# A change to a kernel

A Trainium2 kernel in raw Bass. Each change is traced through the code before it is run; then its result is given, and at the end why.

## The inputs

From the reference program:

~~~python
kernel_name = 'mk_adaln_d1_jaxref_r4_c5a041'
~~~

The reference program's inputs, by name, type and shape:

~~~text
L0_attn_x: float32 [16, 512, 256]
L0_attn_ln1_w: float32 [256]
L0_attn_ln1_b: float32 [256]
L0_attn_ln2_w: float32 [256]
L0_attn_ln2_b: float32 [256]
L0_attn_m1_W_in: float32 [1024, 256]
L0_attn_m1_conv_w: float32 [512, 4]
L0_attn_m1_conv_b: float32 [512]
L0_attn_m1_W_xp: float32 [144, 512]
L0_attn_m1_W_dt: float32 [512, 16]
L0_attn_m1_dt_b: float32 [512]
L0_attn_m1_A_log: float32 [512, 64]
L0_attn_m1_D: float32 [512]
L0_attn_m1_W_out: float32 [256, 512]
L0_attn_m2_W_in: float32 [1024, 256]
L0_attn_m2_conv_w: float32 [512, 4]
L0_attn_m2_conv_b: float32 [512]
L0_attn_m2_W_xp: float32 [144, 512]
L0_attn_m2_W_dt: float32 [512, 16]
L0_attn_m2_dt_b: float32 [512]
L0_attn_m2_A_log: float32 [512, 64]
L0_attn_m2_D: float32 [512]
L0_attn_m2_W_out: float32 [256, 512]
L0_ffn_w1_w: float32 [1024, 256]
L0_ffn_w1_s: float32 [1024]
L0_ffn_w2_w: float32 [1024, 256]
L0_ffn_w2_s: float32 [1024]
L0_ffn_h1_w: float32 [1024, 1024]
L0_ffn_h1_s: float32 [1024]
L0_ffn_h2_w: float32 [1024, 1024]
L0_ffn_h2_s: float32 [1024]
L0_ffn_w3_w: float32 [256, 1024]
L0_ffn_w3_s: float32 [256]
L0_c: float32 [16, 256]
L0_wmod: float32 [256, 1536]
~~~

## The kernel

This version passes the check below. Parts that the changes do not touch are left out, as marked.

~~~python
from contextlib import ExitStack
import concourse.bass as bass
from concourse import mybir
F32 = mybir.dt.float32
F32R = mybir.dt.float32r
ALU = mybir.AluOpType
ACT = mybir.ActivationFunctionType
P = 128
BATCH, T, D = 16, 512, 256
E = 2 * D
N = 64
RANK = D // 16
HID = 1024
TAPS = 4
EPS = 1e-5
EC = E // P
DC = D // P
HC = HID // P
TT = T // P
PAD = TAPS - 1
UNITS = 2 * N
HALVES = 2 * UNITS
DECAY_RING, STATE_RING, ROW_RING = 3, 7, 2
KIND_PARTS = {
    "pre": ("next",),
    "first": ("o0", "p1", "next"),
    "mid": ("early", "o0", "late", "p1", "next"),
    "last": ("early", "o0", "late", "p1"),
    "tail": ("early", "late"),
}
SCAN_PARTS = ("first", "mid", "last")
FOLDS = ((50, 0), (90, 0), (94, 1))
P1_AT, X_AT, NEXT_AT = 6, 66, 81
O1_AT, MIX_AT, N_AT, H_AT, O0_AT, G_AT, W_AT = 2, 13, 24, 46, 78, 83, 117
GAP_F, GAP_HG = 8, (4, 4)
GAPS = {"p1": (2, 1, 2), "next": (2, 1, 2)}
def projection_steps(part, s):
    gap_x, gap_d, gap_z = GAPS[part]
    pe = [(s, part, "T0", 1), (s + 1, part, "T1", 1)]
    act = [(s, part, "T0", 1), (s + 1, part, "T1", 1)]
    dve = []
    for m in range(EC):
        pe.append((s + 2 + gap_x * m, part, f"X{m}", 1))
        act.append((s + 2 + gap_x * m, part, f"X{m}", 1))
        dve += [(s + 3 + gap_x * m + i, part, f"conv{m}{i}", TAPS // 2) for i in range(2)]
    s += 6 + gap_x * (EC - 1)
    act.append((s, part, "xc", 1))
    pe += [(s + 1, part, "BC", 0), (s + 2, part, "BC", 1)]
    act.append((s + 2, part, "BC", 2))
    dve.append((s + 3, part, "BC", 2))
    pe += [(s + 4, part, "L", 0), (s + 5, part, "L", 1)]
    act.append((s + 5, part, "L", 1))
    for m in range(EC):
# ... lines 54 to 65 left out
def norm_steps(part, name, s):
    dve = [(s, part, name + "_stats", TT), (s + 1, part, name + "_aggr", TT), (s + 3, part, name + "_norm", 4 + TT),
           (s + 5, part, name + "_scale", 1), (s + 6, part, name + "_shift", 1)]
    return [(s + 2, part, name + "_rstd", 2)], dve
def side_steps():
# ... lines 71 to 75 left out
    dve += [(MIX_AT + i, "early", f"mix{i}", 1) for i in range(3)]
    for k in range(DC):
        pe_q.append((N_AT + k, "early", f"N{k}", 1))
        act.append((N_AT + k, "early", f"N{k}", 1))
# ... lines 80 to 86 left out
    for kind, part, s, gap in (("H", "early", H_AT, GAP_HG[0]), ("G", "late", G_AT, GAP_HG[1])):
# ... lines 88 to 112 left out
PE_P, PE_Q, ACT_SIDE, DVE_SIDE = side_steps()
PE_STEPS = sorted([(*x, "p") for x in PE_P] + [(*x, "q") for x in PE_Q], key=lambda x: x[0])
def chunks():
    order = ([("early", "O1", "O1b")] + [("early", f"F{c}", f"F{4 * c + 3}") for c in range(4)]
             + [("early", f"H{m}", f"H{m}") for m in range(HC)] + [("o0", "O0", "O0b")]
             + [("late", f"G{m}", f"G{m}") for m in range(HC)] + [("late", "W0", "W1"), ("late", "W1", "W1")])
    read = {x[1:3]: x[0] for x in PE_Q}
    return [(0 if i < 2 else read[order[i - 2][0], order[i - 2][2]] + 1, *c) for i, c in enumerate(order)]
CHUNKS = chunks()
class At:
    def __init__(self, b, kind):
        self.b, self.kind = b, kind
    def has(self, part):
        return part in KIND_PARTS[self.kind]
class Signal:
    def __init__(self, sem, steps, by=1):
        self.sem, self.by = sem, by
        self.steps = steps
        self.total = {k: sum(n for _, part, _, n in steps if part in parts) for k, parts in KIND_PARTS.items()}
    def before(self, at):
        t = self.total
        ahead = {"pre": 0, "first": t["pre"], "mid": t["pre"] + t["first"],
                 "last": t["pre"] + t["first"] + (BATCH - 2) * t["mid"]}
        ahead["tail"] = ahead["last"] + t["last"]
        if at.kind == "mid":
            return (at.b - 1) * (t["mid"] * self.by) + ahead["mid"] * self.by
        return ahead[at.kind] * self.by
    def done(self, at, part, name, k=None):
        count = 0
        for _, p, n, ops in self.steps:
            if p not in KIND_PARTS[at.kind]:
                continue
            if (p, n) == (part, name) and ops:
                return self.before(at) + self.by * (count + (ops if k is None else k + 1))
            count += ops
        raise KeyError((part, name))
def adaln_kernel(nc, x, win, wxp, wdt, wout, f1, h1, h2, w3, cols, rows, c_t, wmod, consts, out):
    ctx = ExitStack()
    with ctx:
        def sb(name, shape, dt=F32):
            return ctx.enter_context(nc.sbuf_tensor(name, shape, dt))
        def sem(name):
            return ctx.enter_context(nc.semaphore(name))
        mod_dram = nc.dram_tensor("mod_rows", (BATCH, 6, D), F32, kind="Internal").ap()
        xn_dram = nc.dram_tensor("xn_rows", (BATCH, T, D), F32, kind="Internal").ap()
# ... lines 158 to 169 left out
        consts_sb = sb("consts_sb", [P, 2 * P + N])
        ident, anti = consts_sb[:, 0:P], consts_sb[:, P:2 * P]
        onehot = sb("onehot", [P, N], F32R)
        eps, one = sb("eps", [P, 1]), sb("one", [P, 1])
        mod_p = sb("mod_p", [P, 2, D])
        mod_q = sb("mod_q", [P, 4, D])
        wp_sb = sb("wp_sb", [P, EC, DC, P])
        wq_sb = sb("wq_sb", [P, 2, 1024])
        decay = sb("decay", [P, DECAY_RING, 2, T])
        state = sb("state", [P, STATE_RING, 2, T])
        rows_sp = sb("rows_sp", [P, ROW_RING, 2, T])
        dt_sb = [sb(f"dt{d}", [P, EC, T]) for d in range(2)]
        xc_sb = [sb(f"xc{d}", [P, EC, T]) for d in range(2)]
        sz_sb = [sb(f"sz{d}", [P, EC, T]) for d in range(2)]
        u_pad = [sb(f"u{d}", [P, EC, PAD + T + 1]) for d in range(2)]
        u_sb = [u[:, :, PAD:PAD + T] for u in u_pad]
        b_parts = [sb(f"b_parts{d}", [P, T], F32R) for d in range(2)]
        c_parts = [sb(f"c_parts{d}", [P, T], F32R) for d in range(2)]
        xa = sb("xa", [P, TT, D])
        x_t = sb("x_t", [P, DC, T])
        o_sb = sb("o_sb", [P, TT, D])
        xn_q = sb("xn_q", [P, TT, D])
        x_q = sb("x_q", [P, TT, D])
        n_t = xn_q[:].rearrange("p a d -> p (a d)").rearrange("p (k t) -> p k t", k=DC)
        hid1 = sb("hid1", [P, HC, T])
        hid2 = sb("hid2", [P, HC, T])
        stats = sb("stats", [P, 2, TT, 6])
        mv = sb("mv", [P, 2, TT, 2])
        ln_v = sb("ln_v", [P, 2, TT])
        rstd = sb("rstd", [P, 2, TT])
        newton = sb("newton", [P, 2, TT])
        wdt_sb = [sz[0:RANK, 1, :] for sz in sz_sb]
        dt_low = [sz[0:RANK, 0, :] for sz in sz_sb]
        wmod_sb = hid1[:, 0:6, :].rearrange("p (k a) t -> p k (a t)", k=DC)
        silu_c = sb("silu_c", [P, DC, BATCH])
        mod_sb = hid2[0:BATCH, 0:3, :].rearrange("p a t -> p (a t)")
        mod_a = hid2[0:BATCH, 3:6, :].rearrange("p a t -> p (a t)")
        y_ps = [ctx.enter_context(nc.psum_tensor(f"y_ps{c}", [P, T], F32)) for c in range(EC)]
        rows_ps = ctx.enter_context(nc.psum_tensor("rows_ps", [P, 2, T], F32))
        p_ps = ctx.enter_context(nc.psum_tensor("p_ps", [P, T], F32))
        q_ps = ctx.enter_context(nc.psum_tensor("q_ps", [P, T], F32))
        loaded = sem("loaded")
        setup_act, setup_dve, setup_pe, mod_stored = (sem(n) for n in ("setup_act", "setup_dve", "setup_pe",
                                                                       "mod_stored"))
        passed = sem("passed")
        rows_spread, rows_copied, decayed, driven, scanned, was_read, summed = (
            sem(n) for n in ("rows_spread", "rows_copied", "decayed", "driven", "scanned", "was_read", "summed"))
        pe_p = Signal(sem("pe_p"), PE_P)
        pe_q = Signal(sem("pe_q"), PE_Q)
        act_side = Signal(sem("act_side"), ACT_SIDE)
        dve_side = Signal(sem("dve_side"), DVE_SIDE)
        x_in = Signal(sem("x_in"), [(0, "next", "x", 1)], 16)
        modp_in = Signal(sem("modp_in"), [(0, "next", "modp", 1)], 16)
        xn_out = Signal(sem("xn_out"), [(0, "next", "xn", 1)], 16)
        q_in = Signal(sem("q_in"), [(0, "early", "q", 3)], 16)
        out_stored = Signal(sem("out_stored"), [(0, "late", "out", 1)], 16)
        wp_in = Signal(sem("wp_in"), [(0, "p1", "w0", 1), (1, "p1", "w1", 1), (2, "next", "w0", 1),
                                      (3, "next", "w1", 1)], 16)
        wdt_in = Signal(sem("wdt_in"), [(0, "p1", "wdt", 1), (1, "next", "wdt", 1)], 16)
        mid_slot = {(part, name): (i + 1) % 2 for i, (_, part, name, _) in enumerate(CHUNKS)}
        def chunk_slot(at, part, name):
            if at.kind == "first":
                return 0
            if at.kind == "tail" and part == "late":
                return 1 - mid_slot[part, name]
            return mid_slot[part, name]
        class ChunkSignal:
            def __init__(self):
                self.sems = [sem("wq_in0"), sem("wq_in1")]
            def counts(self, kind):
                at = At(None, kind)
                n = [0, 0]
                for _, part, name, _ in CHUNKS:
                    if at.has(part):
                        n[chunk_slot(at, part, name)] += 1
                return n
            def loaded(self, at, part, name):
                slot, count = chunk_slot(at, part, name), 0
                for _, p, nm, _ in CHUNKS:
                    if at.has(p) and chunk_slot(at, p, nm) == slot:
                        count += 1
                    if (p, nm) == (part, name):
                        break
                first, mid, last = (self.counts(k)[slot] for k in ("first", "mid", "last"))
                if at.kind == "mid":
                    return (at.b - 1) * (16 * mid) + 16 * (first + count)
                ahead = {"first": 0, "last": first + (BATCH - 2) * mid,
                         "tail": first + (BATCH - 2) * mid + last}[at.kind]
                return 16 * (ahead + count)
        wq_in = ChunkSignal()
        folded = {2 * u + h for u, h in FOLDS}
        reads = [(kind, q) for q in range(HALVES) for kind in (("read", "fold") if q - 2 in folded else ("read",))]
        sums = [q for q in range(HALVES) if q not in folded]
        def of_body(at, per_body, index):
            return at.b * per_body + index
        def read_done(at, kind, q):
            back, q = divmod(q, HALVES)
            return of_body(at, len(reads), back * len(reads) + reads.index((kind, q)) + 1) + 2 * ROW_RING
        def slot_free(at, q):
            last = last_user(q, STATE_RING)
            back, last = divmod(last, HALVES)
            if last in folded:
                return was_read, read_done(at, "fold", last + 2 + back * HALVES)
            return summed, of_body(at, len(sums), back * len(sums) + sums.index(last) + 1) + STATE_RING
        def last_user(q, ring):
            if q >= ring:
                return q - ring
            return max(r for r in range(HALVES) if r % ring == q) - HALVES
        def chunk_view(at, part, name):
            w = wq_sb[:, chunk_slot(at, part, name), :]
            if name[0] in "OW":
                return w.rearrange("p (k n) -> p k n", k=4)
            if name[0] == "F":
                return w.rearrange("p (m w k n) -> p m w k n", m=2, w=2, k=DC)
            return w.rearrange("p (k n) -> p k n", k=HC)
        def bodies(eng, body):
            body(At(-1, "pre"))
            body(At(0, "first"))
            with eng.Fori(1, BATCH - 1) as b:
                body(At(b, "mid"))
            body(At(BATCH - 1, "last"))
            body(At(BATCH, "tail"))
        def last_unit(at):
            return UNITS if at.kind in SCAN_PARTS else 128
        block = ctx.enter_context(nc.Block())
        @block.sync
        def _(sp):
            sp.sem_inc(out_stored.sem, 16)
            sp.dma_start(cols_sb[:], cols).then_inc(loaded, 16)
            sp.dma_start(rows_sb[:], rows.partition_broadcast(P)).then_inc(loaded, 16)
            sp.dma_start(consts_sb[:], consts).then_inc(loaded, 16)
            sp.dma_start(wxp_sb[:], wxp).then_inc(loaded, 16)
            sp.dma_start(silu_c[:], c_t).then_inc(loaded, 16)
            sp.dma_start(wmod_sb, wmod).then_inc(loaded, 16)
            sp.wait_ge(setup_dve, 14)
            sp.dma_start(mod_dram.rearrange("b s d -> b (s d)"), mod_sb).then_inc(mod_stored, 16)
            sp.wait_ge(mod_stored, 16)
            def wait(s, value):
                sp.wait_ge(s, value)
                sp.sem_inc(passed, 1)
            def rows_of(t, b):
                return t[bass.ds(b, 1)].rearrange("a (tt p) d -> p (a tt) d", p=P)
            def load_wp(at, part, c):
                d = 1 if part == "p1" else 0
                if c == 0:
                    if at.kind != "pre":
                        wait(pe_p.sem, pe_p.before(at) if part == "p1" else pe_p.done(at, "p1", "Z3"))
                else:
                    wait(pe_p.sem, pe_p.done(at, part, "X3"))
                sp.dma_start(wp_sb[:], win[d, c]).then_inc(wp_in.sem, 16)
            def load_wdt(at, part):
                d = 1 if part == "p1" else 0
                wait(dve_side.sem, dve_side.done(at, part, "conv31"))
                sp.dma_start(wdt_sb[d], wdt[:, d, :]).then_inc(wdt_in.sem, 16)
            def load_chunk(at, i):
                _, part, name, _ = CHUNKS[i]
                here = [c for c in CHUNKS if at.has(c[1])]
                slot = chunk_slot(at, part, name)
                same = [c for c in here if chunk_slot(at, c[1], c[2]) == slot]
                j = [c[1:3] for c in same].index((part, name))
                if j:
                    wait(pe_q.sem, pe_q.done(at, same[j - 1][1], same[j - 1][3]))
                elif at.kind != "first":
                    wait(pe_q.sem, pe_q.before(at))
                kind, n = name[0], int(name[1:])
                src = {"O": lambda: wout[n], "F": lambda: f1[n], "H": lambda: h1[n],
                       "G": lambda: h2[n], "W": lambda: w3[n]}[kind]()
                sp.dma_start(wq_sb[:, slot, :], src).then_inc(wq_in.sems[slot], 16)
            def load_next(at):
                if at.kind != "pre":
                    wait(pe_p.sem, pe_p.done(at, "p1", "T1"))
                    wait(xn_out.sem, xn_out.before(at))
                    wait(dve_side.sem, dve_side.before(at))
                nxt = at.b + 1
                sp.dma_start(xa[:], rows_of(x, nxt)).then_inc(x_in.sem, 16)
                sp.dma_start(mod_p[:], mod_dram[bass.ds(nxt, 1), 0:2, :].rearrange("a s d -> (a s) d")
                             .partition_broadcast(P)).then_inc(modp_in.sem, 16)
            def store_xn(at):
                wait(dve_side.sem, dve_side.done(at, "next", "h_shift"))
                sp.dma_start(rows_of(xn_dram, at.b + 1), xa[:]).then_inc(xn_out.sem, 16)
            def load_previous(at):
                wait(out_stored.sem, out_stored.before(at) + 16)
                wait(xn_out.sem, xn_out.before(at))
                prev = at.b - 1
                sp.dma_start(xn_q[:], rows_of(xn_dram, prev)).then_inc(q_in.sem, 16)
                sp.dma_start(x_q[:], rows_of(x, prev)).then_inc(q_in.sem, 16)
                sp.dma_start(mod_q[:], mod_dram[bass.ds(prev, 1), 2:6, :].rearrange("a s d -> (a s) d")
                             .partition_broadcast(P)).then_inc(q_in.sem, 16)
            def store_out(at):
                wait(dve_side.sem, dve_side.done(at, "late", "W1"))
                sp.dma_start(rows_of(out, at.b - 1), x_q[:]).then_inc(out_stored.sem, 16)
            def body(at):
                if at.has("early"):
                    load_previous(at)
                for unit in range(UNITS):
                    for i, c in enumerate(CHUNKS):
                        if c[0] == unit and at.has(c[1]):
                            load_chunk(at, i)
                    if unit == max(P1_AT - 5, 0) and at.has("p1"):
                        load_wp(at, "p1", 0)
                    if unit == P1_AT + 3 + 3 * GAPS["p1"][0] and at.has("p1"):
                        load_wp(at, "p1", 1)
                    if unit == P1_AT + 5 + 3 * GAPS["p1"][0] and at.has("p1"):
                        load_wdt(at, "p1")
                    if unit == X_AT - 8 and at.has("next"):
                        load_next(at)
                    if unit == NEXT_AT - 5 and at.has("next"):
                        load_wp(at, "next", 0)
                    if unit == NEXT_AT - 1 and at.has("next"):
                        store_xn(at)
                    if unit == NEXT_AT + 3 + 3 * GAPS["next"][0] and at.has("next"):
                        load_wp(at, "next", 1)
                    if unit == NEXT_AT + 5 + 3 * GAPS["next"][0] and at.has("next"):
                        load_wdt(at, "next")
                    if unit == W_AT + 8 and at.has("late"):
                        store_out(at)
            bodies(sp, body)
            wait(out_stored.sem, 16 * BATCH + 16)
            wait(xn_out.sem, 16 * BATCH)
        @block.tensor
        def _(pe):
            pe.sem_inc(summed, STATE_RING)
            pe.wait_ge(loaded, 16 * 6)
            pe.wait_ge(setup_act, 1)
            for j in range(3):
                for k in range(DC):
                    mm = pe.matmul(y_ps[j][0:BATCH, :], silu_c[:, k, :], wmod_sb[:, k, j * T:(j + 1) * T],
                                   start=(k == 0), stop=(k == DC - 1))
            mm.then_inc(setup_pe, 1)
            pe.wait_ge(setup_dve, 14)
            pe.wait_ge(setup_act, 4)
            def bank_free(at, stream, part, name):
                steps = [s for s in (PE_P if stream == "p" else PE_Q) if at.has(s[1]) and s[3]]
                j = [s[1:3] for s in steps].index((part, name))
                if j:
# ... lines 405 to 413 left out
            def project(at, part, name, quarter):
# ... lines 415 to 417 left out
                if name[0] == "T":
# ... lines 419 to 424 left out
                    for tt in range(TT):
                        at_t = TT - 1 - tt if d else tt
                        mm = pe.matmul(p_ps[:, at_t * P:(at_t + 1) * P], xa[:, tt, k * P:(k + 1) * P],
                                       anti if d else ident, start=True, stop=True)
                elif name[0] in "XZ":
# ... lines 430 to 432 left out
                    if name == "X0":
                        pe.wait_ge(act_side.sem, act_side.done(at, part, "T1"))
                    for k in range(DC):
                        mm = pe.matmul(p_ps[:], wp_sb[:, m, k, :], x_t[:, k, :], start=(k == 0), stop=(k == DC - 1))
                elif name in ("BC", "L"):
                    if name == "BC" and quarter == 0:
                        pe.wait_ge(act_side.sem, act_side.done(at, part, "xc"))
                    for k in range(2 * quarter, 2 * quarter + 2):
# ... lines 441 to 453 left out
            def network(at, part, name, quarter):
# ... lines 455 to 457 left out
                if kind == "O":
                    d, half = int(n[0]), "ab".index(n[1])
                    if half == 0 and quarter == 0:
                        pe.wait_ge(dve_side.sem, dve_side.done(at, part, f"gate{d}"))
                        pe.wait_ge(wq_in.sems[chunk_slot(at, part, f"O{d}")], wq_in.loaded(at, part, f"O{d}"))
                    w = chunk_view(at, part, f"O{d}")
                    for k in range(EC):
# ... lines 465 to 467 left out
                elif kind == "N":
                    k = int(n)
                    if k == 0:
                        pe.wait_ge(dve_side.sem, dve_side.done(at, part, "n_shift"))
                    for tt in range(TT):
                        mm = pe.matmul(q_ps[:, tt * P:(tt + 1) * P], o_sb[:, tt, k * P:(k + 1) * P], ident,
                                       start=True, stop=True)
                elif kind == "F":
# ... lines 476 to 479 left out
                    if j % 4 == 0:
                        pe.wait_ge(wq_in.sems[chunk_slot(at, part, f"F{j // 4}")], wq_in.loaded(at, part, f"F{j // 4}"))
                    w = chunk_view(at, part, f"F{j // 4}")
                    for k in range(DC):
                        mm = pe.matmul(q_ps[:], w[:, m % 2, which, k, :], n_t[:, k, :], start=(k == 0), stop=(k == DC - 1))
                elif kind in "HG":
                    m, src = int(n), (hid1 if kind == "H" else hid2)
                    if quarter == 0:
                        if m == 0 and kind == "H":
                            pe.wait_ge(dve_side.sem, dve_side.done(at, part, "glu3"))
                        if m == 0 and kind == "G":
                            pe.wait_ge(act_side.sem, act_side.done(at, "early", "gelu1"))
                        pe.wait_ge(wq_in.sems[chunk_slot(at, part, name)], wq_in.loaded(at, part, name))
                    w = chunk_view(at, part, name)
                    for k in range(2 * quarter, 2 * quarter + 2):
                        mm = pe.matmul(q_ps[:], w[:, k, :], src[:, k, :], start=(k == 0), stop=(k == HC - 1))
                else:
                    i = int(n)
                    if i == 0 and quarter == 0:
                        pe.wait_ge(act_side.sem, act_side.done(at, part, "gelu3"))
                        for name in ("W0", "W1"):
                            pe.wait_ge(wq_in.sems[chunk_slot(at, part, name)], wq_in.loaded(at, part, name))
                    ws = [chunk_view(at, part, "W0"), chunk_view(at, part, "W1")]
                    r, tt = quarter // 2, 2 * i + quarter // 2
# ... lines 504 to 506 left out
                return mm
            def side(at, unit):
                for s, part, name, n, stream in PE_STEPS:
                    if s != unit or not at.has(part):
                        continue
                    first = min(x[0] for x in PE_STEPS if x[1:3] == (part, name))
                    mm = (project if stream == "p" else network)(at, part, name, s - first)
                    if n:
                        mm.then_inc((pe_p if stream == "p" else pe_q).sem, 1)
            def spread(at, unit):
                d, n = unit // N, unit % N
                if n == 0:
                    if d:
                        pe.wait_ge(dve_side.sem, dve_side.done(at, "p1", "BC"))
                    else:
                        pe.wait_ge(dve_side.sem, dve_side.before(at))
                pe.wait_ge(rows_copied, of_body(at, UNITS, unit) + 1)
                w = onehot[:, n:n + 1].to_broadcast([P, P])
                pe.matmul(rows_ps[:, 0, :], w, b_parts[d][:], start=True, stop=True)
                pe.matmul(rows_ps[:, 1, :], w, c_parts[d][:], start=True, stop=True).then_inc(rows_spread, 1)
            def accumulate(at, q):
                at_q = q % HALVES
                if at_q in folded:
                    return
                unit, h = at_q // 2, at_q % 2
                d, n = unit // N, unit % N
                if n == 0 and h == 0:
                    if d:
                        pe.wait_ge(dve_side.sem, dve_side.done(at, "o0", "Y0", EC - 1))
                    elif at.kind != "first":
                        pe.wait_ge(dve_side.sem, dve_side.done(at, "early", "Y1", EC - 1))
                pe.wait_ge(was_read, read_done(at, "fold" if at_q - 2 in folded else "read", q))
                for j in range(2):
                    mm = pe.matmul(y_ps[2 * h + j][:], ident, state[:, at_q % STATE_RING, j, :],
                                   start=(n == 0), stop=(n == N - 1))
                mm.then_inc(summed, 1)
            def body(at):
                scans = at.kind in SCAN_PARTS
                if scans:
                    spread(at, 0)
                for unit in range(UNITS):
                    behind = (2 * unit - 2, 2 * unit - 1) if unit or at.kind in ("mid", "last", "tail") else ()
                    if unit == 0:
                        for q in behind:
                            accumulate(at, q)
                    if scans and unit + 1 < UNITS:
                        spread(at, unit + 1)
                    side(at, unit)
                    if scans and unit:
                        for q in behind:
                            accumulate(at, q)
            bodies(pe, body)
        @block.scalar
        def _(act):
            act.sem_inc(rows_copied, 1)
            act.wait_ge(loaded, 16 * 6)
            act.activation(silu_c[:], silu_c[:], ACT.Silu).then_inc(setup_act, 1)
            act.activation(onehot[:], consts_sb[:, 2 * P:2 * P + N], ACT.Copy).then_inc(setup_act, 1)
            act.activation(a_neg, a_neg, ACT.Exp).then_inc(setup_act, 1)
            act.wait_ge(setup_act, 3)
            act.activation(a_neg, a_neg, ACT.Copy, scale=-1.0).then_inc(setup_act, 1)
            act.wait_ge(setup_act, 4)
            act.wait_ge(setup_dve, 14)
            def side(at, unit):
                for s, part, name, _ in ACT_SIDE:
                    if s == unit and at.has(part):
                        step(at, part, name)
            def step(at, part, name):
                done = act_side.sem
                def after_pe(signal):
                    act.wait_ge(signal.sem, signal.done(at, part, name))
                if name.endswith("rstd"):
                    i = 0 if part == "next" else 1
                    act.wait_ge(dve_side.sem, dve_side.done(at, part, name[0] + "_aggr"))
                    act.activation(ln_v[:, i, :], mv[:, i, :, 1], ACT.Ln, bias=eps[:]).then_inc(done, 1)
                    act.wait_ge(done, act_side.done(at, part, name, 0))
                    act.activation(rstd[:, i, :], ln_v[:, i, :], ACT.Exp, scale=-0.5).then_inc(done, 1)
                elif part in ("p1", "next"):
                    d = 1 if part == "p1" else 0
                    kind, m = name[0], (int(name[1]) if name[1:].isdigit() else 0)
                    if kind == "T":
                        after_pe(pe_p)
                        act.activation(x_t[:, m, :], p_ps[:], ACT.Copy).then_inc(done, 1)
                    elif kind == "X":
                        after_pe(pe_p)
                        if m == 0 and at.kind != "pre":
                            act.wait_ge(driven, of_body(at, HALVES, 0 if d else 2 * N) + 1)
                            if d == 0:
                                act.wait_ge(pe_q.sem, pe_q.done(at, "o0", "O0b"))
# ... lines 596 to 598 left out
                    elif name == "xc":
                        act.wait_ge(dve_side.sem, dve_side.done(at, part, "conv31"))
                        act.activation(xc_sb[d][:], xc_sb[d][:], ACT.Silu).then_inc(done, 1)
                    elif name == "BC":
                        after_pe(pe_p)
                        if at.kind != "pre" and not (d and at.kind == "first"):
                            act.wait_ge(rows_spread, of_body(at, UNITS, 0 if d else N))
                        act.activation(b_parts[d][0:N, :], p_ps[0:N, :], ACT.Copy).then_inc(done, 1)
                        act.activation(c_parts[d][N:P, :], p_ps[N:P, :], ACT.Copy).then_inc(done, 1)
# ... lines 608 to 610 left out
                    elif kind == "D":
                        after_pe(pe_p)
                        if m == 0 and at.kind != "pre" and not (d and at.kind == "first"):
                            act.wait_ge(decayed, of_body(at, HALVES, 0 if d else 2 * N))
                        act.activation(dt_sb[d][:, m, :], p_ps[:], ACT.Identity, bias=dt_b[:, d, m:m + 1]).then_inc(done, 1)
                    elif name == "abs":
# ... lines 617 to 633 left out
                    else:
                        act.wait_ge(done, act_side.done(at, part, "Z3"))
                        act.activation(sz_sb[d][:], sz_sb[d][:], ACT.Silu).then_inc(done, 1)
                elif name[0] == "N":
                    after_pe(pe_q)
                    act.activation(n_t[:, int(name[1]), :], q_ps[:], ACT.Copy).then_inc(done, 1)
                elif name[0] == "F":
                    after_pe(pe_q)
                    j = int(name[1:])
                    act.activation((hid2 if j % 2 else hid1)[:, j // 2, :], q_ps[:], ACT.Identity,
                                   scale=scales[:, j % 2, j // 2:j // 2 + 1]).then_inc(done, 1)
                elif name in ("silu0", "silu1"):
                    i = int(name[4])
                    act.wait_ge(done, act_side.done(at, part, f"F{HC * (i + 1) - 1}"))
                    h = hid1[:, 4 * i:4 * i + 4, :]
                    act.activation(h, h, ACT.Silu).then_inc(done, 1)
                elif name[0] in "HG":
                    after_pe(pe_q)
                    m, s = int(name[1]), 2 if name[0] == "H" else 3
                    if name == "H0":
                        act.wait_ge(dve_side.sem, dve_side.done(at, part, "glu3"))
                    act.activation((hid2 if s == 2 else hid1)[:, m, :], q_ps[:], ACT.Identity,
                                   scale=scales[:, s, m:m + 1]).then_inc(done, 1)
                elif name.startswith("gelu"):
                    i = int(name[4])
                    act.wait_ge(done, act_side.done(at, part, f"{'HG'[i // 2]}{4 * (i % 2) + 3}"))
                    h = (hid2 if i < 2 else hid1)[:, 4 * (i % 2):4 * (i % 2) + 4, :]
                    act.activation(h, h, ACT.Gelu).then_inc(done, 1)
                else:
                    after_pe(pe_q)
                    i = "ab".index(name[2])
                    if i == 0 and at.kind != "first":
                        act.wait_ge(pe_q.sem, pe_q.done(at, "early", "N1"))
                    act.activation(o_sb[:, 2 * i:2 * i + 2, :], q_ps[:].rearrange("p (a n) -> p a n", a=2),
                                   ACT.Copy).then_inc(done, 1)
            def copy_rows(at, unit):
                act.wait_ge(rows_spread, of_body(at, UNITS, unit + 1))
                act.wait_ge(was_read, read_done(at, "read", 2 * (unit - ROW_RING) + 1))
                act.activation(rows_sp[:, unit % ROW_RING], rows_ps[:], ACT.Copy).then_inc(rows_copied, 1)
            def decays(at, unit):
                d, n = unit // N, unit % N
                if n == 0:
                    if d:
                        act.wait_ge(dve_side.sem, dve_side.done(at, "p1", "dt"))
                    else:
                        act.wait_ge(dve_side.sem, dve_side.before(at))
                for h in range(2):
                    q = 2 * unit + h
                    act.wait_ge(scanned, of_body(at, HALVES, last_user(q, DECAY_RING) + 1) + DECAY_RING)
                    for j in range(2):
                        c = 2 * h + j
                        ins = act.activation(decay[:, q % DECAY_RING, j, 1:T], dt_sb[d][:, c, 1:T], ACT.Exp,
                                             scale=a_neg[:, d, c, n:n + 1])
                    ins.then_inc(decayed, 1)
            def body(at):
                for unit in range(UNITS):
                    if at.kind in SCAN_PARTS:
                        copy_rows(at, unit)
                        decays(at, unit)
                    side(at, unit)
            bodies(act, body)
        @block.vector
        def _(dve):
            made = [0]
            def setup(ins):
                made[0] += 1
                ins.then_inc(setup_dve, 1)
                dve.wait_ge(setup_dve, made[0])
            dve.sem_inc(scanned, DECAY_RING)
            dve.sem_inc(driven, 1)
            setup(dve.memset(eps[:], EPS))
            setup(dve.memset(one[:], 1.0))
            setup(dve.memset(decay[:, :, :, 0:1], 0.0))
            for u in u_pad:
                setup(dve.memset(u[:, :, 0:PAD], 0.0))
            dve.wait_ge(loaded, 16 * 6)
            dve.wait_ge(setup_pe, 1)
            seg = mod_sb.rearrange("p (s d) -> p s d", s=6)
            seg_a = mod_a.rearrange("p (s d) -> p s d", s=6)
            for j in range(3):
                setup(dve.tensor_copy(mod_sb[:, j * T:(j + 1) * T], y_ps[j][0:BATCH, :]))
            for s in (1, 4):
                setup(dve.tensor_scalar(seg[:, s, :], seg[:, s, :], 1.0, None, ALU.add))
            g, ga = seg[:, 2:6:3, :], seg_a[:, 2:6:3, :]
            setup(dve.scalar_tensor_tensor(ga, g, -1.0, g, ALU.mult, ALU.max))
            setup(dve.tensor_scalar(ga, ga, 0.25, None, ALU.max))
            setup(dve.tensor_scalar(g, g, 0.0, 2.0, ALU.is_ge, ALU.mult))
            setup(dve.scalar_tensor_tensor(g, g, -1.0, ga, ALU.add, ALU.mult))
            def side(at, unit):
                for s, part, name, n in DVE_SIDE:
                    if s == unit and at.has(part):
                        step(at, part, name, n)
            def step(at, part, name, n_ops):
                k = [0]
                def emit(ins, settle=False):
                    ins.then_inc(dve_side.sem, 1)
                    k[0] += 1
                    if settle:
                        dve.wait_ge(dve_side.sem, dve_side.done(at, part, name, k[0] - 1))
                def over_tiles(row):
                    return row.unsqueeze(1).to_broadcast([P, TT, D])
                if name in ("Y0", "Y1"):
                    d = int(name[1])
                    dve.wait_ge(summed, of_body(at, len(sums), sums.index(2 * N) if d == 0 else 0) + STATE_RING)
                    for c in range(EC):
                        emit(dve.scalar_tensor_tensor(xc_sb[d][:, c, :], xc_sb[d][:, c, :], d_skip[:, d, c:c + 1],
# ... lines 740 to 750 left out
                elif name[1:2] == "_":
                    kind = name[0]
                    src, dst, scale, shift = {
                        "o": (o_sb, o_sb, ln2w, ln2b), "n": (x_q, o_sb, mod_q[:, 2, :], mod_q[:, 1, :]),
                        "x": (xa, xa, mod_p[:, 1, :], mod_p[:, 0, :]), "h": (xa, xa, ln1w, ln1b)}[kind]
                    i = 0 if part == "next" else 1
                    if name[2:] == "stats":
                        if kind == "x":
                            dve.wait_ge(x_in.sem, x_in.done(at, "next", "x"))
                        for tt in range(TT):
                            emit(dve.bn_stats(stats[:, i, tt, :], src[:, tt, :]), tt == TT - 1)
                    elif name[2:] == "aggr":
                        dve.sem_inc(passed, 1)
                        for tt in range(TT):
                            emit(dve.bn_aggr(mv[:, i, tt, :], stats[:, i, tt, :]), tt == TT - 1)
                    elif name[2:] == "norm":
                        dve.wait_ge(act_side.sem, act_side.done(at, part, kind + "_rstd"))
                        v, r, t = mv[:, i, :, 1], rstd[:, i, :], newton[:, i, :]
                        emit(dve.scalar_tensor_tensor(t, v, EPS, r, ALU.add, ALU.mult), True)
                        emit(dve.tensor_tensor(t, t, r, ALU.mult), True)
                        emit(dve.tensor_scalar(t, t, -0.5, 1.5, ALU.mult, ALU.add), True)
                        emit(dve.tensor_tensor(r, r, t, ALU.mult), True)
                        for tt in range(TT):
                            emit(dve.tensor_scalar(dst[:, tt, :], src[:, tt, :], mv[:, i, tt, 0:1],
                                                   rstd[:, i, tt:tt + 1], ALU.subtract, ALU.mult), tt == TT - 1)
                    elif name[2:] == "scale":
                        if kind == "x":
# ... lines 778 to 834 left out
            def drive(at, q):
                unit, h = q // 2, q % 2
                d = unit // N
                if q == 0:
                    dve.wait_ge(dve_side.sem, dve_side.before(at))
                elif q == 2 * N:
                    dve.wait_ge(dve_side.sem, dve_side.done(at, "p1", "u"))
                if h == 0:
                    dve.wait_ge(rows_copied, of_body(at, UNITS, unit + 1) + 1)
                dve.wait_ge(*slot_free(at, q))
                dve.tensor_tensor(state[:, q % STATE_RING], u_sb[d][:, 2 * h:2 * h + 2, :],
                                  rows_sp[:, unit % ROW_RING, 0, :].unsqueeze(1).to_broadcast([P, 2, T]), ALU.mult).then_inc(driven, 1)
            def scan(at, q):
                dve.wait_ge(decayed, of_body(at, HALVES, q + 1))
                dve.wait_ge(driven, of_body(at, HALVES, q + 1) + 1)
                flat = state[:, q % STATE_RING].rearrange("p j t -> p (j t)")
                dve.tensor_tensor_scan(flat, decay[:, q % DECAY_RING].rearrange("p j t -> p (j t)"), flat, 0.0,
                                       ALU.mult, ALU.add).then_inc(scanned, 1)
            def body(at):
                scans = at.kind in SCAN_PARTS
                if scans:
                    drive(at, 0)
                for unit in range(UNITS):
                    if scans:
                        for q in (2 * unit, 2 * unit + 1):
                            if q + 1 < HALVES:
                                drive(at, q + 1)
                            scan(at, q)
                    side(at, unit)
            bodies(dve, body)
        @block.gpsimd
        def _(pool):
            pool.sem_inc(was_read, 2 * ROW_RING)
            def body(at):
                if at.kind not in SCAN_PARTS:
                    return
                for kind, q in reads:
                    unit = q // 2
                    slot, before = state[:, q % STATE_RING], state[:, (q - 2) % STATE_RING]
                    if kind == "fold":
                        pool.wait_ge(was_read, read_done(at, "read", q))
                        pool.tensor_tensor(slot, slot, before, ALU.add).then_inc(was_read, 1)
                        continue
                    pool.wait_ge(scanned, of_body(at, HALVES, q + 1) + DECAY_RING)
                    if q % 2 == 0:
                        pool.wait_ge(rows_copied, of_body(at, UNITS, unit + 1) + 1)
                    pool.tensor_tensor(slot, slot, rows_sp[:, unit % ROW_RING, 1, :].unsqueeze(1).to_broadcast([P, 2, T]),
                                       ALU.mult).then_inc(was_read, 1)
            bodies(pool, body)
_ORDER = ["x", "win", "wxp", "wdt", "wout", "f1", "h1", "h2", "w3", "cols", "rows", "c_t", "wmod", "consts"]
def kernel(**inputs):
# ... lines 886 to 915 left out
    for name in _ORDER:
        a = np.ascontiguousarray(arrays[name])
        data[f"in_{name}"] = a
        args.append(nc.dram_tensor(f"in_{name}", a.shape, mybir.dt.from_np(a.dtype), kind="ExternalInput").ap())
    out = nc.dram_tensor("out", (BATCH, T, D), F32, kind="ExternalOutput").ap()
# ... lines 921 to 924 left out
~~~

## The check

Each version is built for the chip and then run in the instruction-level simulator with its race detector on. The run must end, and the outputs must be finite and agree with the reference within bounds. A version can fail by a data race, a semaphore race, a deadlock, NaN or inf, wrong values, a read of memory that it has not written, or a refusal by the build. The simulator fills memory that was never written with NaN and refuses most reads of bytes that still belong to an earlier tile.

## Change 1, to the kernel above

~~~diff
--- before.py
+++ after.py
@@ -20,7 +20,7 @@
 PAD = TAPS - 1
 UNITS = 2 * N
 HALVES = 2 * UNITS
-DECAY_RING, STATE_RING, ROW_RING = 3, 7, 2
+DECAY_RING, STATE_RING, ROW_RING = 3, 7, 3
 KIND_PARTS = {
     "pre": ("next",),
     "first": ("o0", "p1", "next"),
@@ -197,11 +197,11 @@
         mv = sb("mv", [P, 2, TT, 2])
         ln_v = sb("ln_v", [P, 2, TT])
         rstd = sb("rstd", [P, 2, TT])
-        newton = sb("newton", [P, 2, TT])
+        newton = ln_v
         wdt_sb = [sz[0:RANK, 1, :] for sz in sz_sb]
         dt_low = [sz[0:RANK, 0, :] for sz in sz_sb]
         wmod_sb = hid1[:, 0:6, :].rearrange("p (k a) t -> p k (a t)", k=DC)
-        silu_c = sb("silu_c", [P, DC, BATCH])
+        silu_c = xa[:, 0, 0:DC * BATCH].rearrange("p (k b) -> p k b", k=DC)
         mod_sb = hid2[0:BATCH, 0:3, :].rearrange("p a t -> p (a t)")
         mod_a = hid2[0:BATCH, 3:6, :].rearrange("p a t -> p (a t)")
         y_ps = [ctx.enter_context(nc.psum_tensor(f"y_ps{c}", [P, T], F32)) for c in range(EC)]
@@ -299,7 +299,7 @@
             sp.dma_start(rows_sb[:], rows.partition_broadcast(P)).then_inc(loaded, 16)
             sp.dma_start(consts_sb[:], consts).then_inc(loaded, 16)
             sp.dma_start(wxp_sb[:], wxp).then_inc(loaded, 16)
-            sp.dma_start(silu_c[:], c_t).then_inc(loaded, 16)
+            sp.dma_start(silu_c, c_t).then_inc(loaded, 16)
             sp.dma_start(wmod_sb, wmod).then_inc(loaded, 16)
             sp.wait_ge(setup_dve, 14)
             sp.dma_start(mod_dram.rearrange("b s d -> b (s d)"), mod_sb).then_inc(mod_stored, 16)
@@ -544,13 +544,14 @@
                 scans = at.kind in SCAN_PARTS
                 if scans:
                     spread(at, 0)
+                    spread(at, 1)
                 for unit in range(UNITS):
                     behind = (2 * unit - 2, 2 * unit - 1) if unit or at.kind in ("mid", "last", "tail") else ()
                     if unit == 0:
                         for q in behind:
                             accumulate(at, q)
-                    if scans and unit + 1 < UNITS:
-                        spread(at, unit + 1)
+                    if scans and unit + 2 < UNITS:
+                        spread(at, unit + 2)
                     side(at, unit)
                     if scans and unit:
                         for q in behind:
@@ -560,7 +561,7 @@
         def _(act):
             act.sem_inc(rows_copied, 1)
             act.wait_ge(loaded, 16 * 6)
-            act.activation(silu_c[:], silu_c[:], ACT.Silu).then_inc(setup_act, 1)
+            act.activation(silu_c, silu_c, ACT.Silu).then_inc(setup_act, 1)
             act.activation(onehot[:], consts_sb[:, 2 * P:2 * P + N], ACT.Copy).then_inc(setup_act, 1)
             act.activation(a_neg, a_neg, ACT.Exp).then_inc(setup_act, 1)
             act.wait_ge(setup_act, 3)
~~~

### Trace

1. The diff, in order.
 - `ROW_RING` 2 → 3: `rows_sp` becomes `[P, 3, 2, T]`. The slot index `unit % ROW_RING`, the initial `was_read` increment `2 * ROW_RING`, `read_done`, and the `copy_rows` wait all follow it.
 - `newton = ln_v`: the Newton scratch shares the log buffer.
 - `silu_c` becomes a view of `xa[:, 0, 0:32]`.
 - The `silu_c` DMA and Silu activation lose their `[:]`.
 - PE `body`: `spread(at, 1)` is added ahead of the loop, and the loop issues `spread(at, unit + 2)` instead of `unit + 1`. This touches `rows_ps` (two banks, not deepened), `rows_spread` and `rows_copied`.

2. Space. `rows_sp` grows by 4096 bytes per partition; `newton` (32) and `silu_c` (128) go, so the net is +3936.
 - Printed buffers before the change: 1280+256+8+2048+4096+4096+8192 = 19976. `decay` 12288, `state` 28672 and `rows_sp` 8192 give 69128. `dt`, `xc` and `sz` at 16384 each give 118280. `u_pad` 16512 gives 134792, and `b_parts` with `c_parts` 8192 give 142984.
 - Five 4096-byte buffers (`xa`, `x_t`, `o_sb`, `xn_q`, `x_q`) give 163464. `hid1` and `hid2` give 196232, and the small ones (192+64+32+32+32+128) give 196712.
 - After the change this is 200648. The Trainium skill gives about 208 KiB usable, so about 12,200 bytes remain for `cols_sb`, `rows_sb` and `wxp_sb`, whose shapes are left out. The total cannot be completed; nothing printed shows an overflow.

3. `silu_c` in `xa`. Who else writes `xa` before the setup matmuls have read it? The first is `load_next` in the "pre" body, on SP after `sp.wait_ge(setup_dve, 14)` and `mod_stored`. DVE reaches 14 only after `dve.wait_ge(setup_pe, 1)`, which is attached to the last setup matmul. The DMA that fills `silu_c` is counted in `loaded` at 96, which ACT awaits; PE awaits `setup_act` ≥ 1. The three ACT setup increments issued first come from one in-order engine. Bytes are written under the view before they are read, so this closes.

4. `newton = ln_v`. ACT writes `ln_v[:, i]`, waits on its own increment, then `Exp` reads it into `rstd`. DVE `norm` waits for `act_side.done(at, part, kind + "_rstd")`, both operations, before writing `t`. The next ACT `Ln` on that `i` waits for a later `_aggr`; DVE executes in order and its four Newton operations each settle. `i` separates "next" from the others. No conflict.

5. `was_read` values. Initial 6; `len(reads)` = 259. `copy_rows` at unit 0, "first": q = -5 gives (-1, 251), index 254, value -259+255+6 = 2. Unit 2: q = -1 gives 6. Both are met at the start. Unit 3: q = 1 gives 2+6 = 8, two reads, right for slot 0.

6. The ring across bodies. 128 % 3 = 2, so unit 126 uses slot 0 and unit 127 slot 1, while unit 0 of the next body uses slot 0 and waits only for unit 125. Is unit 0 covered otherwise? At unit 127 PE runs `accumulate` for q = 252 and 253, each waiting for its Pool read, before the next body's `spread(at, 0)`. ACT's copy waits for that spread, so unit 126's reads are behind it.
 Unit 1 goes to slot 1, last read by Pool for q = 254, 255. Its `copy_rows` waits for q = -3, that is 253. The new `spread(at, 1)` stands ahead of the `unit == 0` accumulates of 254 and 255. The decays wait for `scanned`, not for Pool. On the printed lines the ACT write of slot 1 and Pool's reads of q = 254 and 255 are unordered: a race, reachable from batch 1 on.

7. The deeper lookahead within a body. `spread(at, v)` has `pe.wait_ge(rows_copied, of_body(at, UNITS, unit) + 1)`. With one initial increment, spread v needs copies 0..v-1.
 - Before the loop, "first": spread 0 needs value 1, met. Spread 1 needs 2, copy 0; ACT's first scan work is `copy_rows(0)`, needing `rows_spread` 1. Met.
 - Trip unit 0: spread 2 needs 3, copy 1. ACT order is `copy_rows(0)`, `decays(0)`, `side(0)`, `copy_rows(1)`, so copy 1 stands behind ACT `side(0)`.
 - Trip u in general: spread u+2 needs copy u+1, which ACT issues only after its `side(u)`. PE issues its own `side(u)` after spread u+2.

8. Does any ACT `side(u)` wait for PE work of the same `side(u)`? `projection_steps` begins `pe = [(s, part, "T0", 1), ...]` and `act = [(s, part, "T0", 1), ...]`: both at the same s. ACT's branch for "T" is `after_pe(pe_p)`, that is `act.wait_ge(pe_p.sem, pe_p.done(at, part, "T0"))`. The call inside `side_steps` is left out, but the lists are built together and `P1_AT` is 6. The printed N steps have the same form: `pe_q.append((N_AT + k, ...))` and `act.append((N_AT + k, ...))`, with `after_pe(pe_q)`.

9. Run by hand at unit 6, "first", part "p1". PE runs spread 8, which waits `rows_copied` ≥ 9, copies 0..7. ACT has done copies 0..6 (value 8) and `decays(6)`, and stands in `side(6)`, waiting for `pe_p` T0. PE would increment T0 only in `side(6)`, after spread 8. ACT would make copy 7 only after `side(6)`. Does another engine increment either semaphore? `rows_copied` has only the initial increment and `copy_rows`; `pe_p` only PE's `side`. Nobody breaks the cycle. With the former `unit + 1`, spread 7 needed only copy 6, which precedes ACT's `side(6)`.

10. Could queue reordering release it? The Trainium skill allows TensorE only to pull weight loads ahead; matmuls stay in program order, and a sequencer wait is passed in order. The circular wait stands.

11. Weighing. The unordered slot 1 access of step 6 needs the second scanning body. The circular wait of step 9 arises in the first scanning body on every schedule, and if the hidden call placed T0 at another s below 126, it would arise there. The "pre" body does no scans and passes. The forecast is a hang in which PE waits for copy 7 and ACT for T0.

Verdict before the run: it deadlocks (chance of passing: 3 in 100).

### Result

The version deadlocked.

~~~text
DeadlockException: Deadlock detected!
simulate(): machine quiescent with 11 timeline(s) still parked — deadlock:
  Core 0: PE waits for ACT, ACT waits for PE.
  The program has branches, so an instruction said to be still to come may never run.
  Core 0: PE is stuck at I-623 (Matmult, kernel.py:525): rows_copied (Sem107) is 8 and must be >= 9. ACT I-6339 (Activation, kernel.py:673) would add 1, but comes 2 instructions after I-6336, where ACT is stuck; 376 more instructions would add to it.
  Core 0: ACT is stuck at I-6336 (Activation, kernel.py:590): pe_p (Sem113) is 16 and must be >= 17. PE I-630 (Matmult, kernel.py:427) would add 1, but comes 6 instructions after I-623, where PE is stuck; 79 more instructions would add to it.
  Core 0: DVE is stuck at I-11742 (EventSemaphore, just before kernel.py:846): rows_copied (Sem107) is 8 and must be >= 9. ACT I-6339 (Activation, kernel.py:673) would add 1, but comes 2 instructions after I-6336, where ACT is stuck; 376 more instructions would add to it.
  Core 0: PL is stuck at I-18109 (TensorTensor, kernel.py:882): scanned (Sem110) is 16 and must be >= 17. DVE I-11746 (TensorScalarPtr, kernel.py:852) would add 1, but comes 3 instructions after I-1
~~~

## Trying a fix

Step 9 holds: PE's rows_copied 8, needing 9, is spread 8 wanting copy 7; ACT's pe_p 16, needing 17, is T0. Spread must follow `side(at, unit)`. Step 6's unordered slot 1 also needs a wait on the slot's real last reader.

~~~diff
--- before.py
+++ after.py
@@ -551,7 +551,7 @@
                         for q in behind:
                             accumulate(at, q)
+                    side(at, unit)
                     if scans and unit + 2 < UNITS:
                         spread(at, unit + 2)
-                    side(at, unit)
                     if scans and unit:
                         for q in behind:
@@ -670,5 +670,6 @@
             def copy_rows(at, unit):
                 act.wait_ge(rows_spread, of_body(at, UNITS, unit + 1))
-                act.wait_ge(was_read, read_done(at, "read", 2 * (unit - ROW_RING) + 1))
+                last = unit - ROW_RING if unit >= ROW_RING else max(r for r in range(UNITS) if r % ROW_RING == unit) - UNITS
+                act.wait_ge(was_read, read_done(at, "read", 2 * last + 1))
                 act.activation(rows_sp[:, unit % ROW_RING], rows_ps[:], ACT.Copy).then_inc(rows_copied, 1)
             def decays(at, unit):
~~~

PE now issues T0 before waiting for copy 7, so ACT can pass `side(6)`. Spread u+2 still precedes the accumulates of trip u, on which copy u+1 does not depend. Units 0, 1 and 2 now wait for reads 253, 255 and 251 of the previous body; in "first" these are counts 4, 6 and 2, covered by the initial 6. Left-out side waits remain the main risk. Chance of passing: 88 in 100.

The patched version passed the check.

The run confirms that the patched version ends, without a reported race and with outputs in bounds; it was not run on a chip, and neither hunk was tested alone. The order cures the cycle and gives up issuing spread u+2 ahead of PE's `side(u)`. "Spread must follow" is too strong: an earlier `copy_rows` on ACT could serve. "Spread u+2 still precedes the accumulates of trip u" fails at unit 0 of "mid" and "last".

## Why change 1 failed

The deciding rule is in the code's waits and instruction order: an engine must not wait for a copy that its partner issues only after work waiting on that engine's own later instructions. Before the change, spread u+1 needed nothing behind ACT's `side(u)`, and 128 % 2 = 0 made `unit - ROW_RING` right across bodies. TensorE's matmuls stay in program order, so a chip would likely hang too (not run).

The trace in hindsight. Steps 7 to 9 decided it. Step 8 rested on the left-out call inside `side_steps` for T0's unit; the message settles that, since the counts it prints put ACT in `side(6)`, waiting for T0 of "p1".

The failing run stopped before step 6's unordered access to row slot 1 could arise, so no run shows that race. In the patched version unit 1 takes `last` as 127 - 128 = -1, so `copy_rows` waits for the read of q = 255 rather than 253. Step 2's space total stayed open on left-out shapes; the patched version did build and run.

To carry over. When one engine's lookahead in a ring is deepened, check that the engine it waits for issues the matching step before any work that waits on the first engine's later work. Where the ring does not divide the units per body, also recompute the last user of each slot across bodies.
